# A change to a kernel

A Trainium2 kernel in raw Bass. Each change is traced through the code before it is run; then its result is given, and at the end why.

## The inputs

From the reference program:

~~~python
kernel_name = 'mk_xattn_ffn_d4_seqx_r8_6b9866'
~~~

The reference program's inputs, by name, type and shape:

~~~text
x: float32 [32, 56, 128]
ctx_512: float32 [32, 1500, 64]
L0_xattn_Wq: float32 [128, 1024]
L0_xattn_Wk: float32 [64, 1024]
L0_xattn_Wv: float32 [64, 1024]
L0_xattn_Wo: float32 [1024, 128]
L0_xattn_bo: float32 [128]
L0_ffn_Wgate: float32 [128, 8]
L0_ffn_bgate: float32 [8]
L0_ffn_W1: float32 [8, 128, 256]
L0_ffn_b1: float32 [8, 256]
L0_ffn_W2: float32 [8, 128, 256]
L0_ffn_b2: float32 [8, 256]
L0_ffn_Wg: float32 [8, 256, 256]
L0_ffn_bg: float32 [8, 256]
L0_ffn_Wl: float32 [8, 256, 256]
L0_ffn_bl: float32 [8, 256]
L0_ffn_W3: float32 [8, 256, 128]
L0_ffn_b3: float32 [8, 128]
L1_xattn_Wq: float32 [128, 128]
L1_xattn_Wkv: float32 [256, 64]
L1_xattn_Wo: float32 [128, 128]
L1_ffn_rhs: float32 [128, 128]
L2_xattn_Wq: float32 [128, 128]
L2_xattn_bq: float32 [128]
L2_xattn_Wk: float32 [64, 128]
L2_xattn_bk: float32 [128]
L2_xattn_Wv: float32 [64, 128]
L2_xattn_bv: float32 [128]
L2_xattn_Wo: float32 [128, 128]
L2_xattn_bo: float32 [128]
L2_ffn_w_freq_real: float32 [128, 128]
L2_ffn_w_freq_imag: float32 [128, 128]
L2_ffn_bias: float32 [128]
L3_xattn_ln1_g: float32 [128]
L3_xattn_ln1_b: float32 [128]
L3_xattn_ln2_g: float32 [128]
L3_xattn_ln2_b: float32 [128]
L3_xattn_a1_wq: float32 [16, 128, 32]
L3_xattn_a1_wk: float32 [16, 128, 32]
L3_xattn_a1_wv: float32 [16, 128, 32]
L3_xattn_a1_li1_w: float32 [512, 128]
L3_xattn_a1_li1_b: float32 [128]
L3_xattn_a1_lnx_g: float32 [128]
L3_xattn_a1_lnx_b: float32 [128]
L3_xattn_a1_lny_g: float32 [128]
L3_xattn_a1_lny_b: float32 [128]
L3_xattn_a1_ln3_g: float32 [128]
L3_xattn_a1_ln3_b: float32 [128]
L3_xattn_a1_li2_w: float32 [128, 512]
L3_xattn_a1_li2_b: float32 [512]
L3_xattn_a1_li3_w: float32 [512, 128]
L3_xattn_a1_li3_b: float32 [128]
L3_xattn_a2_wq: float32 [16, 128, 32]
L3_xattn_a2_wk: float32 [16, 64, 32]
L3_xattn_a2_wv: float32 [16, 64, 32]
L3_xattn_a2_li1_w: float32 [512, 128]
L3_xattn_a2_li1_b: float32 [128]
L3_xattn_a2_lnx_g: float32 [128]
L3_xattn_a2_lnx_b: float32 [128]
L3_xattn_a2_lny_g: float32 [64]
L3_xattn_a2_lny_b: float32 [64]
L3_xattn_a2_ln3_g: float32 [128]
L3_xattn_a2_ln3_b: float32 [128]
L3_xattn_a2_li2_w: float32 [128, 512]
L3_xattn_a2_li2_b: float32 [512]
L3_xattn_a2_li3_w: float32 [512, 128]
L3_xattn_a2_li3_b: float32 [128]
L3_ffn_router_w: float32 [16, 128]
L3_ffn_router_b: float32 [16]
L3_ffn_w1: float32 [512, 128]
L3_ffn_b1: float32 [512]
L3_ffn_w2: float32 [128, 512]
L3_ffn_b2: float32 [128]
~~~

## The kernel

This version passes the check below. Parts that the changes do not touch are left out, as marked.

~~~python
from contextlib import ExitStack
import concourse.bass as bass
from concourse import mybir
F32 = mybir.dt.float32
BF16 = mybir.dt.bfloat16
ALU = mybir.AluOpType
ACT = mybir.ActivationFunctionType
AX = mybir.AxisListType
B, NQ, D = 32, 56, 128
NP = B // 2
M, C = 1500, 64
KT, KP = 12, 125
H = 16
HQ = H * NQ
# ... lines 15 to 20 stand in the diff
    def __init__(self, new_sem):
        self.new_sem = new_sem
        self.q = {e: [] for e in ("pe", "act", "dve", "pool", "sp")}
        self.pending = {e: [] for e in self.q}
        self.seen = {e: {} for e in self.q}
        self.dma_count = {}
        self.stores = []
        self.era = 0
        self.start_era("in")
    def start_era(self, name):
        self.sem = {e: self.new_sem(f"{name}_{e}") for e in ("pe", "act", "dve", "pool")}
        self.count = {e: 0 for e in self.sem}
    def put(self, e, fn, *waits, sig=True):
        need = []
        if e == "pool" and self.count[e]:
            waits += ([(self.sem[e], self.count[e])],)
        for w in self.pending[e] + list(waits):
            for s, v in (w if isinstance(w, list) else [w]):
                if self.seen[e].get(s.name, 0) < v:
                    self.seen[e][s.name] = v
                    need.append((s, v))
        self.pending[e] = []
        if not sig:
            self.q[e].append((need, fn, None, 0))
            return []
        self.count[e] += 1
        self.q[e].append((need, fn, self.sem[e], 1))
        return [(self.sem[e], self.count[e])]
    def dma(self, sem, out, in_, *waits, e="sp"):
        need = []
        for w in self.pending[e] + list(waits):
            for s, v in w:
                if self.seen[e].get(s.name, 0) < v:
                    self.seen[e][s.name] = v
                    need.append((s, v))
        self.pending[e] = []
        self.dma_count[sem.name] = self.dma_count.get(sem.name, 0) + 16
        self.q[e].append((need, lambda g: g.dma_start(out, in_), sem, 16))
        return [(sem, self.dma_count[sem.name])]
    def all_done(self):
        return [(self.sem[e], self.count[e]) for e in self.sem if self.count[e]]
    def fence(self):
        done = self.all_done()
        for e in self.pending:
            self.pending[e] = self.pending[e] + [done]
# ... lines 66 to 72 left out
def build(nc, a, out):
    with ExitStack() as ctx:
        def sb(name, shape, dt=F32):
            return ctx.enter_context(nc.sbuf_tensor(name, shape, dt))
        def sem(name):
            return ctx.enter_context(nc.semaphore(name))
        P = Prog(sem)
        put = P.put
        def mm(o, l, r, start, stop, *w, sig=True):
            return put("pe", lambda g: g.matmul(o, l, r, start=start, stop=stop, skip_group_check=True), *w, sig=sig)
        def tr(o, i, idn, *w, sig=True):
            return put("pe", lambda g: g.transpose(o, i, idn), *w, sig=sig)
        def act(o, i, f, *w, bias=0.0, scale=1.0):
            return put("act", lambda g: g.activation(o, i, f, bias=bias, scale=scale), *w)
        def tt(e, o, x, y, op, *w):
            return put(e, lambda g: g.tensor_tensor(o, x, y, op), *w)
        def ts(o, x, s1, s2, op0, op1, *w, e="dve"):
            if s2 is None:
                return put(e, lambda g: g.tensor_scalar(o, x, s1, None, op0), *w)
            return put(e, lambda g: g.tensor_scalar(o, x, s1, s2, op0, op1), *w)
        def stt(o, x, s, y, op0, op1, *w):
            return put("dve", lambda g: g.scalar_tensor_tensor(out=o, in0=x, scalar=s, in1=y, op0=op0, op1=op1), *w)
        def red(o, x, op, *w, negate=False, mag=False):
            return put("dve", lambda g: g.tensor_reduce(o, x, AX.X, op, negate=negate, apply_absolute_value=mag), *w)
        def cp(e, o, x, *w):
            if e == "act":
                return act(o, x, ACT.Copy, *w)
            return put(e, lambda g: g.tensor_copy(o, x), *w)
        def zero(e, o, v=0.0):
            return put(e, lambda g: g.memset(o, v))
        ps = ctx.enter_context(nc.psum_tensor("ps", [128, 4096], F32))
        def bank(k, n=512):
            return ps[:, 512 * k:512 * k + n]
        x = sb("x", [128, NP, D])
        xn = sb("xn", [128, NP, D])
        xT = sb("xT", [128, NP * 128])
        idf = sb("idf", [128, 128])
        idb = sb("idb", [128, 128], BF16)
        one = sb("one", [128, 128])
        crow = sb("crow", [1, 128])
# ... lines 113 to 117 left out
        mhalf = sb("mhalf", [128, NP])
        small = sb("small", [128, 64])
        big = sb("big", [128, 21504])
        wa = sb("wa", [128, H * 128])
        wb = sb("wb", [128, H * 128])
        wst = sb("wst", [128, 6144])
        Qh = big[:, 0:7168].bitcast(BF16).rearrange("p (b n) -> p b n", b=HB)
        Ql = big[:, 7168:14336].bitcast(BF16).rearrange("p (b n) -> p b n", b=HB)
        O = big[:, 14336:21504].rearrange("p (b j c) -> p b j c", b=HB, j=NJ)
        cTs = sb("cTs", [128, 2 * M])
        cT = [cTs[:, M * i:M * i + M] for i in range(2)]
        cx = sb("cx", [128, 7608])
        cs = [cx[:, 750 * i:750 * i + 750].bitcast(BF16) for i in range(3)]
        chx = [cx[0:67, 2250 + 750 * i:3000 + 750 * i].bitcast(BF16) for i in range(2)]
        cn = [cx[0:KP, 3750 + 768 * i:4518 + 768 * i].rearrange("p (t c) -> p t c", t=KT) for i in range(2)]
        cnb = [cx[0:KP, 5286 + 774 * i:6060 + 774 * i].bitcast(BF16).rearrange("p (t c) -> p t c", t=KT) for i in range(3)]
# ... lines 134 to 139 stand in the diff
        rden = [sb(f"rden{i}", [128, NJ]) for i in range(2)]
        s_in = sem("s_in")
        s_w = sem("s_w")
        s_e = [sem("s_e0"), sem("s_e1")]
# ... lines 144 to 150 stand in the diff
        free = [[] for _ in range(8)]
        turn = [0]
        def take():
            k = turn[0] % 8
            turn[0] += 1
            return k, free[k]
        def evac_e(n):
            return "act" if n % 2 else "dve"
        zx = zero("dve", x[:, :, :])
        zm = zero("pool", mhalf[:, :], -0.5)
        zo = zero("pool", one[:, :], 1.0)
# ... lines 162 to 196 left out
        def tok8(t, c):
            return t[:, 512 * c:512 * c + 512].rearrange("p (b q) -> p b q", q=64)[:, :, 0:NQ]
        def q8(k):
            return bank(k, 448).rearrange("p (b q) -> p b q", q=NQ)
        def fold(n, nd, wq, wk, wv, wo, dup, ready):
# ... lines 202 to 215 left out
            for h0 in range(0, H, 4):
                k, w = take()
                for h in range(h0, h0 + 4):
                    t = mm(bank(k)[0:n, 128 * (h - h0):128 * (h - h0) + 128], wv[0:nd, h, :], wo[0:nd, h, :], True, True,
                           w, ready, sig=(h == h0 + 3))
# ... lines 221 to 223 left out
        def load_w(names, ready=[]):
            views, at, t = [], 0, []
            for name in names:
                d, h, n = a[name].shape
                v = wst[0:d, at:at + h * n].rearrange("d (h n) -> d h n", h=h)
                at += h * n
                t = P.dma(s_w, v, a[name], ready)
                views.append(v)
            return views, t
        def rows_in(names):
            at, t, o = 0, [], []
            for name in names:
                n = a[name].shape[1]
                t = P.dma(s_w, rowb[0:1, at:at + n], a[name])
                o.append(rowb[0:1, at:at + n])
                at += n
# ... lines 240 to 436 stand in the diff
            for k in range(8):
                free[k] = []
        ctxN, ctxT = a["ctxN"], a["ctxT"]
        (wq, wk, wv), tw = load_w(["L0q", "L0k", "L0v"])
        wo0 = big[0:64, 0:2048].rearrange("d (h n) -> d h n", h=H)
        P.dma(s_w, wo0, a["L0o"])
        tw = P.dma(s_w, crow[:, :], a["L0bo"])
        n = layernorm(x, xn)
# ... lines 445 to 451 stand in the diff
        tri = wst[:, 4224:4224 + 64].rearrange("p (i j) -> p i j", i=E)
        P.dma(s_w, tri, a["tri8"])
        b3 = wst[0:E, 4352:4480]
        P.dma(s_w, b3, a["b3"])
        ebias = wst[:, 4480:4480 + 64].rearrange("p (e k) -> p e k", e=E)
        tw = P.dma(s_w, ebias, a["ebias"])
        ew = [wst[:, 0:2048], wst[:, 2048:4096]]
        ew3 = [wst[:, 4608:4864], wst[:, 4864:5120]]
# ... lines 460 to 466 left out
        def rank_sel(val, nb, ne, top, tri_, sel, ready, g1, g2):
# ... lines 468 to 470 left out
            for p in range(nb):
                t1 = tt("dve", g1[:, p], vj[:, p], vi[:, p], ALU.is_ge, ready)
                t2 = tt("dve", g2[:, p], vj[:, p], vi[:, p], ALU.is_gt, ready)
                t1 = tt("dve", g1[:, p], g1[:, p], tri_, ALU.mult, t1)
                t2 = tt("dve", g1[:, p], g1[:, p], g2[:, p], ALU.max, t1, t2)
# ... lines 476 to 489 left out
        free[k] = t
        t_s = rank_sel(lg, NP, E, 2, tri, sel, t, g1, g2)
        t1 = red(small[:, 0:NP], lg, ALU.max, t)
        t1 = tt("dve", lg, lg, small[:, 0:NP].unsqueeze(2).broadcast_to([128, NP, E]), ALU.subtract, t1, t_s)
        t1 = act(lg, lg, ACT.Exp, t1)
        t1 = tt("dve", comb, lg, sel, ALU.mult, t1, t_s)
        t2 = red(small[:, 16:16 + NP], comb, ALU.add, t1)
        t2 = put("dve", lambda g: g.reciprocal(small[:, 32:32 + NP], small[:, 16:16 + NP]), t2)
        t_c = tt("dve", comb, comb, small[:, 32:32 + NP].unsqueeze(2).broadcast_to([128, NP, E]), ALU.mult, t2)
        for g4 in range(4):
            k, w = take()
            for q in range(4):
                t = tr(bank(k)[0:E, 128 * q:128 * q + 128], comb[:, 4 * g4 + q, :], idf[:, :], w, t_c, sig=(q == 3))
            free[k] = cp("act", combT[:, 512 * g4:512 * g4 + 512], bank(k)[0:E, :], t)
        t_ct = free[k]
        t_acc = {}
        for p in range(NP):
            k, w = take()
            t = mm(bank(k, 128), combT[:, 128 * p:128 * p + 128], b3, True, True, w, t_ct)
            free[k] = t_acc[p] = tt("dve", x[:, p, :], x[:, p, :], bank(k, 128), ALU.add, t)
        z1 = [big[:, 0:896], big[:, 896:1792]]
        zz = [big[:, 1792:2688], big[:, 2688:3584]]
# ... lines 512 to 517 stand in the diff
            s = e % 2
            w1 = ew[s][:, 0:256]
            w2 = ew[s][:, 256:512]
            wg = ew[s][:, 512:1024].rearrange("p (k n) -> p k n", k=2)
            wl = ew[s][:, 1024:1536].rearrange("p (k n) -> p k n", k=2)
# ... lines 523 to 528 stand in the diff
                    cols = slice(128 * f, 128 * f + 128)
                    half = slice(448 * f, 448 * f + 448)
                    k1, w = take()
                    t1 = mm(bank(k1, 448), w1[:, cols], tok8(xT, c), True, True, w, te[e])
                    k2, w = take()
                    t2 = mm(bank(k2, 448), w2[:, cols], tok8(xT, c), True, True, w)
                    free[k1] = act(z1[u][:, half], bank(k1, 448), ACT.Identity, t1, z_use[u], bias=ebias[:, e, f:f + 1])
                    free[k2] = stt(zz[u][:, half], bank(k2, 448), ebias[:, e, 2 + f:3 + f], z1[u][:, half],
                                   ALU.add, ALU.mult, t2, free[k1], z_use[u])
                    t_zf += free[k2]
                t_o = []
                for f in range(2):
                    cols = slice(128 * f, 128 * f + 128)
                    half = slice(448 * f, 448 * f + 448)
                    k1, w = take()
                    for i in range(2):
                        t1 = mm(bank(k1, 448), wg[:, i, cols], zz[u][:, 448 * i:448 * i + 448], i == 0, i == 1,
                                w, t_zf[0:i + 1], sig=(i == 1))
                    k2, w = take()
                    for i in range(2):
                        t2 = mm(bank(k2, 448), wl[:, i, cols], zz[u][:, 448 * i:448 * i + 448], i == 0, i == 1,
                                w, sig=(i == 1))
                    ta = act(sg[u][:, half], bank(k1, 448), ACT.Sigmoid, t1, o_use[u], bias=ebias[:, e, 4 + f:5 + f])
                    tb = stt(sg[u][:, half], bank(k1, 448), ebias[:, e, 4 + f:5 + f], sg[u][:, half], ALU.add, ALU.mult, ta)
# ... lines 553 to 560 left out
                for q in range(4):
                    p = 4 * c + q
                    for i in range(2):
                        t = mm(bank(k)[:, 128 * q:128 * q + 128], oo[u][:, 512 * i + 128 * q:512 * i + 128 * q + 128],
                               w3[:, i, :], i == 0, i == 1, w, t_o, sig=(i == 1))
                    if q == 3:
                        o_use[u] = t
                        te_use = t
                for q in range(4):
                    p = 4 * c + q
                    t_acc[p] = stt(x[:, p, :], bank(k)[:, 128 * q:128 * q + 128], comb[:, p, e:e + 1], x[:, p, :],
                                   ALU.mult, ALU.add, o_use[u], t_acc[p])
                    r += t_acc[p]
# ... lines 574 to 579 stand in the diff
        tw = P.dma(s_w, wo1, a["L1o"])
        t0 = zero("pool", crow[:, :])
        n = layernorm(x, xn)
# ... lines 583 to 589 stand in the diff
        qf = big[:, 0:2048].rearrange("p (b d) -> p b d", b=NP)
        xq = big[:, 2048:3072].bitcast(BF16)
        rq = wst[:, 128:256]
        rqb = wst[:, 256:320].bitcast(BF16)
        dg = wst[:, 384:512]
        rsb = wst[:, 512:640]
        amax = small[:, 0:17]
        scl = small[:, 17:34]
        inv = small[:, 34:51]
        t1 = red(amax[:, 0:NP], xn[:, :, :], ALU.max, sum(n, []), mag=True)
        t2 = red(amax[:, 16:17], rT, ALU.max, tw, mag=True)
        t = ts(scl, amax, 1e-12, 1.0 / 127.0, ALU.max, ALU.mult, t1, t2)
# ... lines 602 to 612 left out
        free[k] = t_r
# ... lines 614 to 617 left out
        free[k] = t_b
# ... lines 619 to 624 left out
        (wq, wk, wv), tw = load_w(["L2q", "L2k", "L2v"])
# ... lines 626 to 629 left out
        (bo2,), tw = rows_in(["L2bo"])
        n = layernorm(x, xn)
        transpose_all(xn, n, (xT, None, None))
        fold(64, 8, wq, wk, wv, wo2, True, tw)
        k, w = take()
        for h in range(H):
            for r in range(2):
                t = mm(bank(k)[64 * r:64 * r + 64, h:h + 1], wk[0:8, h, :], bqv[:, 0, h:h + 1], True, True, w, tw)
        qbias = small[:, 0:H]
        free[k] = cp("dve", qbias, bank(k, H), t)
        k, w = take()
        mm(bank(k, 128)[0:1], one[0:1, 0:1], bo2, True, False, w, sig=False)
        for h in range(H):
# ... lines 643 to 649 stand in the diff
        P.dma(s_w, wf, a["wfreq"])
        tw = P.dma(s_w, crow[:, :], a["L2bias"])
        n = layernorm(x, xn)
        t_x = transpose_all(xn, n, (xT, None, None))
        tq = wst[:, 640:896].rearrange("p (k n) -> p k n", k=2)
        mat = wst[:, 896:1024]
        cosm, sinm, nsin = dft[:, 0, :], dft[:, 1, :], dft[:, 2, :]
        k, w = take()
        mm(bank(k, 128), wf[:, 0, :], cosm, True, False, w, tw)
        mm(bank(k, 128), wf[:, 1, :], sinm, False, True)
        mm(bank(k)[:, 128:256], wf[:, 0, :], sinm, True, False)
        nw = ts(wst[:, 1024:1152], wf[:, 1, :], -1.0, None, ALU.mult, None, tw)
        t = mm(bank(k)[:, 128:256], wst[:, 1024:1152], cosm, False, True, nw)
        t = ts(tq, bank(k, 256).rearrange("p (k n) -> p k n", k=2), 1.0 / 128.0, None, ALU.mult, None, t)
        free[k] = t
        k, w = take()
        mm(bank(k, 128), tq[:, 0, :], cosm, True, False, w, t)
        t = mm(bank(k, 128), tq[:, 1, :], sinm, False, True)
        free[k] = t_m = cp("act", mat, bank(k, 128), t)
        for p in range(NP):
            k, w = take()
# ... lines 671 to 718 stand in the diff
        xn2 = sb("xn2", [128, NP, D])
        load_v("L3vec", vec[:, :])
        gb = cx[:, 2048:2816].rearrange("p (k n) -> p k n", k=6)
        tw = load_v("L3bc", gb)
        Lx = cx[:, 0:2048].rearrange("p (b d) -> p b d", b=NP)
        yb = xn
        yTt = cTs[:, 0:2048]
        def affine(buf, g, b, ready):
            done = []
            for p in range(NP):
                t = tt("pool", buf[:, p, :], buf[:, p, :], g, ALU.mult, ready[p], tw)
                done.append(tt("pool", buf[:, p, :], buf[:, p, :], b, ALU.add, t))
            return done
        def mlp(src, dst, v0, l2, l3, brow, twm):
# ... lines 733 to 735 left out
            zs = [zero("pool", h) for h in hid]
# ... lines 737 to 755 left out
        (wq, wk, wv), _ = load_w(["a1q", "a1k", "a1v"])
        woa = big[0:32, 0:2048].rearrange("d (h n) -> d h n", h=H)
        P.dma(s_w, woa, a["a1o"])
        (a1b1, a1b3, a2b1, a2b3), tw = rows_in(["a1b1", "a1b3", "a2b1", "a2b3"])
# ... lines 760 to 774 left out
        tw = P.dma(s_w, maskt, a["mask"])
# ... lines 776 to 780 left out
        OT = [big[:, 17024 + 2048 * i:17024 + 2048 * i + 2048].rearrange("c (h q) -> c h q", h=H) for i in range(2)]
        zs = [zero("pool", o) for o in OT]
        OT_use = [[], []]
        for b0 in range(0, B, HB):
# ... lines 785 to 852 left out
        tw = P.dma(s_w, l3, a["a1l3"])
# ... lines 854 to 857 left out
        layer("L3f")
        (wq, wk, wv), tw = load_w(["a2q", "a2k", "a2v"])
        woa = big[0:32, 0:2048].rearrange("d (h n) -> d h n", h=H)
        tw = P.dma(s_w, woa, a["a2o"])
        n = layernorm(Lx, xn2)
        n = affine(xn2, gb[:, 4, :], gb[:, 5, :], n)
        P.fence()
        for p in range(NP):
            tt("pool", x[:, p, :], x[:, p, :], xn2[:, p, :], ALU.add)
        cp("act", crow[:, :], a2b1)
        n = layernorm(xn2, xn)
# ... lines 869 to 875 stand in the diff
        tw = P.dma(s_w, l3, a["a2l3"])
        for p in range(NP):
            t = tt("pool", x[:, p, :], x[:, p, :], xn2[:, p, :], ALU.add)
        P.pending["dve"].append(t)
        mlp(xn2, x, 12, l2, l3, a2b3, tw)
        layer("L4")
        rw = wst[:, 0:16]
        P.dma(s_w, rw, a["routerT"])
        f1 = wst[:, 128:640].rearrange("p (m n) -> p m n", m=4)
        P.dma(s_w, f1, a["w1T"])
        f2 = wst[:, 640:1152].rearrange("p (m n) -> p m n", m=4)
# ... lines 887 to 895 left out
        tw = P.dma(s_w, rbr, a["routerb"])
# ... lines 897 to 909 left out
        free[k] = t
# ... lines 911 to 926 left out
        zs = [zero("pool", h) for h in hid]
# ... lines 928 to 984 left out
    def rows(w, d):
        return w.reshape(H, d, w.shape[1]).transpose(1, 0, 2)
# ... lines 987 to 1026 left out
    zero = np.zeros(128, np.float32)
# ... lines 1028 to 1057 left out
~~~

## The check

Each version is built for the chip and then run in the instruction-level simulator with its race detector on. The run must end, and the outputs must be finite and agree with the reference within bounds. A version can fail by a data race, a semaphore race, a deadlock, NaN or inf, wrong values, a read of memory that it has not written, or a refusal by the build. The simulator fills memory that was never written with NaN and refuses most reads of bytes that still belong to an earlier tile.

## Change 1, to the kernel above

~~~diff
--- before.py
+++ after.py
@@ -15,6 +15,7 @@
 NJ = HQ // 128
 HB = 16
 EPS = 1e-5
+ACT_J = ()
 E, F = 8, 256
 RND = 12582912.0
 class Prog:
@@ -134,6 +135,8 @@
         pf = [wst[:, HQ * i:HQ * i + HQ] for i in range(3)]
         pl = [wst[:, 2688 + 448 * i:3136 + 448 * i].bitcast(BF16) for i in range(3)]
         raw = [wst[:, 4032 + 903 * i:4935 + 903 * i].rearrange("p (j c) -> p j c", j=NJ) for i in range(2)]
+        mb = cTs
+        mf = cTs
         mx = [sb(f"mx{i}", [128, NJ, 3]) for i in range(2)]
         nm = [sb(f"nm{i}", [128, 3, NJ]) for i in range(2)]
         m3 = [sb(f"m3{i}", [128, NJ, 3], BF16) for i in range(2)]
@@ -144,7 +147,7 @@
         s_cT = [sem("s_cT0"), sem("s_cT1")]
         s_cn = [sem("s_cn0"), sem("s_cn1")]
         s_sT = [sem("s_sT0"), sem("s_sT1")]
-        s_sn = [sem("s_sn0"), sem("s_sn1")]
+        s_sn = [sem("s_sn0"), sem("s_sn1"), sem("s_sn2")]
         s_out = sem("s_out")
         yT = nc.dram_tensor("ynT", [B, C, M], F32).ap()
         yN = nc.dram_tensor("ynN", [B, KP, KT * C], F32).ap()
@@ -240,197 +243,231 @@
             return o, t
         wbv = wb[:, :].rearrange("p (h n) -> p h n", h=H)
         wav = wa[:, :].rearrange("p (h n) -> p h n", h=H)
-        def cross(name, scale, srcN, srcT, qsrc, add_to, bias=None):
-            def project(b0):
-                for c in range(HB // 8):
-                    for h in range(H):
-                        k, w = take()
-                        t = mm(bank(k, 448), wav[:, h, :], tok8(qsrc, b0 // 8 + c), True, True, w)
-                        o = slice(8 * c, 8 * c + 8), slice(NQ * h, NQ * h + NQ)
-                        bq = 0.0 if bias is None else bias[:, h:h + 1]
-                        t1 = act(Qh[:, o[0], o[1]], q8(k), ACT.Identity, t, bias=bq)
-                        bl = 0.0 if bias is None else bias[0:64, h:h + 1]
-                        t2 = stt(Ql[0:64, o[0], o[1]], q8(k)[0:64], bl, Qh[0:64, o[0], o[1]],
-                                 ALU.add, ALU.subtract, t, t1)
-                        free[k] = t1 + t2
-            def attend(b0):
-                cT_free, cn_free = [[], []], [[], []]
-                cs_use, chx_use = [[], [], []], [[], []]
-                cnb_use = [[], [], []]
-                t_cT, t_cn, t_cs, t_cl, t_chx, t_cnb, t_cnl = {}, {}, {}, {}, {}, {}, {}
-                s1_free = [[], []]
-                s2_free = [[], [], []]
-                n1, n2 = [0], [0]
-                t_max, t_nm, t_m3, t_rows = {}, {}, {}, {}
-                pf_free = [[], [], []]
-                t_exp, t_pl, t_pv = {}, {}, {}
-                pv_free = []
-                raw_free = [[], []]
-                def load(k):
-                    s = k % 2
-                    P.dma(s_cT[s], cT[s][0:64, :], srcT[b0 + k], cT_free[s])
-                    t_cT[k] = P.dma(s_cT[s], cT[s][64:128, :], srcT[b0 + k], cT_free[s])
-                    t_cn[k] = P.dma(s_cn[s], cn[s][:, :, :].rearrange("p t c -> p (t c)"), srcN[b0 + k], cn_free[s])
-                def cast_a(k):
-                    s, u = k % 2, k % 3
-                    t_cs[k] = act(cs[u], cT[s], ACT.Copy, t_cT[k], cs_use[u])
-                    t_cl[k] = tt("pool", cs[u][64:128, :], cT[s][64:128, :], cs[u][64:128, :], ALU.subtract, t_cs[k])
-                def cast_b(k):
-                    s = k % 2
-                    t_chx[k] = act(chx[s][0:64, :], cT[s][0:64, :], ACT.Copy, t_cT[k], chx_use[s])
-                    cT_free[s] = t_chx[k] + t_cl[k]
-                def cast_c(k):
-                    s, u = k % 2, k % 3
-                    t_cnb[k] = act(cnb[u][:, :, 0:C], cn[s][:, :, :], ACT.Copy, t_cn[k], cnb_use[u])
-                    t_cnl[k] = tt("pool", cnb[u][:, :, C + 1:], cn[s][:, :, :], cnb[u][:, :, 0:C], ALU.subtract, t_cnb[k])
-                    cn_free[s] = t_cnl[k]
-                def chunk(k, n):
-                    j, c = n // 3, n % 3
-                    s = n1[0] % 2
-                    n1[0] += 1
-                    t = mm(bank(s, 500), Qh[:, k, 128 * j:128 * j + 128], cs[k % 3][:, 500 * c:500 * c + 500], True, True,
-                           s1_free[s], t_cl[k])
-                    s1_free[s] = t_max[k] = red(mx[k % 2][:, j, c:c + 1], bank(s, 500), ALU.max, t)
-                def maxima(k):
-                    s = k % 2
-                    q = nm[s]
-                    t = red(q[:, 0, :], mx[s][:, :, :], ALU.max, t_max[k], t_m3.get(k - 2, []), negate=True)
-                    for n in range(3):
-                        t = put("pool", lambda g, n=n: g.tensor_copy(m3[s][:, :, n], q[:, n, :]), t, t_rows.get(k - 2, []))
-                        if n < 2:
-                            t = tt("pool", q[:, n + 1, :], q[:, n, :], m3[s][:, :, n], ALU.subtract, t)
-                    t_m3[k] = t
-                def rows(k):
-                    done = []
-                    for j0, j1 in ((0, 4), (4, NJ)):
-                        s = n2[0] % 3
-                        n2[0] += 1
-                        for j in range(j0, j1):
-                            t = mm(bank(2 + s)[64:67, 128 * (j - j0):128 * (j - j0) + 128], m3[k % 2][:, j, :], idb[:, :],
-                                   True, True, s2_free[s], t_m3[k], sig=(j == j1 - 1))
-                        s2_free[s] = cp("act", Ql[64:67, k, 128 * j0:128 * j1], bank(2 + s)[64:67, 0:128 * (j1 - j0)], t)
-                        done += s2_free[s]
-                        t_rows[k] = t
-                    return done
-                t_neg = {}
-                def scores(T):
-                    k, t = divmod(T, KT)
-                    u, r = k % 3, T % 3
-                    done = []
-                    for hf in range(2):
-                        s = n2[0] % 3
-                        n2[0] += 1
-                        cols = slice(448 * hf, 448 * hf + 448)
-                        keys = slice(KP * t, KP * t + KP)
-                        mm(bank(2 + s, 448)[0:KP], cs[u][:, keys], Qh[:, k, cols], True, False,
-                           s2_free[s], t_cl[k], sig=False)
-                        w = mm(bank(2 + s, 448)[0:KP], chx[k % 2][:, keys], Ql[0:67, k, cols], False, True, t_neg[k], t_chx[k])
-                        if t == KT - 1:
-                            cs_use[u] = chx_use[k % 2] = w
-                        s2_free[s] = act(pf[r][0:KP, cols], bank(2 + s, 448)[0:KP], ACT.Exp, w, pf_free[r], scale=scale)
-                        done += s2_free[s]
-                    t_exp[T] = done
-                def rest(T):
-                    r = T % 3
-                    t_pl[T] = tt("dve", pl[r][0:KP, :], pf[r][0:KP, :], pf[r][0:KP, :].bitcast(BF16)[:, 1::2],
-                                 ALU.subtract, t_exp[T], pf_free[r])
-                def pv(T):
-                    k, t = divmod(T, KT)
-                    u, r = k % 3, T % 3
-                    ph = pf[r][0:KP, :].bitcast(BF16)[:, 1::2]
-                    for j in range(NJ):
-                        o = bank(5 + j // 3)
-                        at = 129 * (j % 3)
-                        cols = slice(128 * j, 128 * j + 128)
-                        mm(o[:, at:at + 129], ph[:, cols], cnb[u][:, t, :], t == 0 and j % 3 == 0, False,
-                           pv_free, t_pl[T], t_cnl[k], sig=False)
-                        w = mm(o[:, at:at + 65], pl[r][0:KP, cols], cnb[u][:, t, 0:65], False, t == KT - 1,
-                               sig=(j == NJ - 1))
-                    pf_free[r] = w
-                    t_pv[T] = w
-                    if t == KT - 1:
-                        cnb_use[u] = w
-                def finish(k):
-                    s = k % 2
-                    done = []
-                    for g in range(3):
-                        n = min(3, NJ - 3 * g)
-                        done += cp("act", raw[s][:, 3 * g:3 * g + n, :].rearrange("p j c -> p (j c)"),
-                                   bank(5 + g, 129 * n), t_pv[KT * k + KT - 1], raw_free[s])
-                    pv_free[:] = done
-                    t = put("dve", lambda g: g.reciprocal(rden[s][:, :], raw[s][:, :, C]), done, raw_free[s])
-                    t1 = tt("pool", O[:, k, :, :], raw[s][:, :, 0:C], raw[s][:, :, C + 1:], ALU.add, done)
-                    t2 = tt("pool", O[:, k, :, :], O[:, k, :, :], rden[s][:, :].unsqueeze(2).broadcast_to([128, NJ, C]),
-                            ALU.mult, t, t1)
-                    raw_free[s] = t2
-                for T in range(-26, KT * HB + 3):
-                    for k in range(HB):
-                        if T == KT * k - 26:
-                            load(k)
-                        if T == KT * k - 23:
-                            cast_a(k)
-                        if T == KT * k - 10:
-                            cast_b(k)
-                        if T == KT * k - 19:
-                            cast_c(k)
-                        if T == KT * k - 3:
-                            maxima(k)
-                        if T == KT * k - 2:
-                            t_neg[k] = rows(k)
-                        if T == KT * k + KT + 2:
-                            finish(k)
-                    if 0 <= T < KT * HB:
-                        scores(T)
-                    for k in range(HB):
-                        for n in range(21):
-                            if T == KT * k - 16 + n * KT // 21:
-                                chunk(k, n)
-                    if 0 <= T - 1 < KT * HB:
-                        rest(T - 1)
-                    if 0 <= T - 2 < KT * HB:
-                        pv(T - 2)
-            def gather(b0):
-                oT = [wst[0:64, 0:2048], wst[0:64, 2048:4096]]
-                zs = [zero("pool", o) for o in oT]
-                o_free = [[], []]
-                n = 0
-                for pp in range(HB // 2):
-                    ob = oT[pp % 2].rearrange("c (h q) -> c h q", h=H)
-                    t_o = []
-                    for r in range(2):
-                        ka = 2 * (n % 3)
-                        n += 1
-                        w = free[ka] + free[ka + 1]
-                        for j in range(NJ):
-                            t = tr(ps[0:64, 512 * ka + 128 * j:512 * ka + 128 * j + 128], O[:, 2 * pp + r, j, :], idf[:, :],
-                                   w, sig=(j == NJ - 1))
-                        e = evac_e(r)
-                        t_o += cp(e, ob[:, :, 64 * r:64 * r + NQ],
-                                  ps[0:64, 512 * ka:512 * ka + HQ].rearrange("c (h q) -> c h q", h=H),
-                                  t, zs[pp % 2], o_free[pp % 2])
-                        free[ka] = free[ka + 1] = t_o
-                    k = 6 + pp % 2
-                    p = b0 // 2 + pp
-                    mm(bank(k, 128), one[0:1, :], crow[0:1, :], True, False, free[k], sig=False)
-                    for h in range(H):
-                        t = mm(bank(k, 128), ob[:, h, :], wbv[0:64, h, :], False, h == H - 1, t_o, sig=(h == H - 1))
-                    o_free[pp % 2] = t
-                    free[k] = tt("dve", add_to[:, p, :], add_to[:, p, :], bank(k, 128), ALU.add, t)
+        def cross(scale, srcN, srcT, qsrc, add_to, bias=None):
             for k in range(3):
                 if k < 2:
                     zero("pool", chx[k][64:67, :], 1.0)
                 zero("pool", cnb[k][:, :, C:C + 1], 1.0)
-            for b0 in range(0, B, HB):
-                project(b0)
-                P.fence()
-                attend(b0)
-                P.fence()
-                for k in range(8):
-                    free[k] = []
-                gather(b0)
-                P.fence()
-                for k in range(8):
-                    free[k] = []
+            ob = xn[0:64, :, :].rearrange("c p d -> c (p d)").rearrange("c (h q) -> c h q", h=H)
+            t_ob = zero("pool", ob)
+            def project_mm(c, h, k, w):
+                return mm(bank(k, 448), wav[:, h, :], tok8(qsrc, c), True, True, w)
+            def project_split(c, h, k, t, w):
+                at = 8 * (c % 2)
+                o = slice(at, at + 8), slice(NQ * h, NQ * h + NQ)
+                bq = 0.0 if bias is None else bias[:, h:h + 1]
+                t1 = act(Qh[:, o[0], o[1]], q8(k), ACT.Identity, t, w, bias=bq)
+                bl = 0.0 if bias is None else bias[0:64, h:h + 1]
+                t2 = stt(Ql[0:64, o[0], o[1]], q8(k)[0:64], bl, Qh[0:64, o[0], o[1]],
+                         ALU.add, ALU.subtract, t, t1, w)
+                return t1 + t2
+            t_proj = {}
+            for h in range(H):
+                k, w = take()
+                t_proj[0] = free[k] = project_split(0, h, k, project_mm(0, h, k, w), [])
+            P.fence()
+            for k in range(8):
+                free[k] = []
+            cT_free, cn_free = [[], []], [[], []]
+            cs_use, chx_use, cnb_use = [[], [], []], [[], []], [[], [], []]
+            t_cT, t_cn, t_cs, t_cl, t_chx, t_cnb, t_cnl = {}, {}, {}, {}, {}, {}, {}
+            s1_free, s2_free = [[], []], [[], [], []]
+            n1, n2 = [0], [0]
+            t_max, t_m3, t_rows, t_neg = {}, {}, {}, {}
+            pf_free = [[], [], []]
+            t_exp, t_pl, t_pv, t_last, t_fin, t_gone = {}, {}, {}, {}, {}, {}
+            pv_free = []
+            raw_free = [[], []]
+            def load(k):
+                s = k % 2
+                P.dma(s_cT[s], cT[s][0:64, :], srcT[k], cT_free[s])
+                t_cT[k] = P.dma(s_cT[s], cT[s][64:128, :], srcT[k], cT_free[s])
+                t_cn[k] = P.dma(s_cn[s], cn[s].rearrange("p t c -> p (t c)"), srcN[k], cn_free[s])
+            def cast_a(k):
+                s, u = k % 2, k % 3
+                t_cs[k] = act(cs[u], cT[s], ACT.Copy, t_cT[k], cs_use[u])
+                t_cl[k] = tt("pool", cs[u][64:128, :], cT[s][64:128, :], cs[u][64:128, :], ALU.subtract, t_cs[k])
+            def cast_b(k):
+                s = k % 2
+                t_chx[k] = act(chx[s][0:64, :], cT[s][0:64, :], ACT.Copy, t_cT[k], chx_use[s])
+                cT_free[s] = t_chx[k] + t_cl[k]
+            def cast_c(k):
+                s, u = k % 2, k % 3
+                t_cnb[k] = act(cnb[u][:, :, 0:C], cn[s], ACT.Copy, t_cn[k], cnb_use[u])
+                t_cnl[k] = tt("pool", cnb[u][:, :, C + 1:], cn[s], cnb[u][:, :, 0:C], ALU.subtract, t_cnb[k])
+                cn_free[s] = t_cnl[k]
+            def chunk(k, n):
+                j, c = n // 3, n % 3
+                s = n1[0] % 2
+                n1[0] += 1
+                t = mm(bank(s, 500), Qh[:, k % HB, 128 * j:128 * j + 128], cs[k % 3][:, 500 * c:500 * c + 500], True, True,
+                       s1_free[s], t_cl[k], t_proj[k // 8])
+                if j in ACT_J:
+                    s1_free[s] = act(mb[:, c, :], bank(s, 500), ACT.Copy, t, mb_free)
+                    if c == 2:
+                        ta = tt("dve", mf[:, :, 0:250], mb[:, :, 0:250], mb[:, :, 250:500], ALU.max, s1_free[s], mf_free)
+                        mb_free[:] = ta
+                        tb = tt("dve", mf[:, :, 250:376], mf[:, :, 0:126], mf[:, :, 124:250], ALU.max, ta)
+                        t_max[k] = red(mx[k % 2][:, j, :], mf[:, :, 250:376], ALU.max, tb)
+                        mf_free[:] = t_max[k]
+                else:
+                    s1_free[s] = t_max[k] = red(mx[k % 2][:, j, c:c + 1], bank(s, 500), ALU.max, t)
+            mb_free, mf_free = [], []
+            def maxima(k):
+                s = k % 2
+                q = nm[s]
+                t = red(q[:, 0, :], mx[s][:, :, :], ALU.max, t_max[k], t_m3.get(k - 2, []), negate=True)
+                for n in range(3):
+                    t = put("pool", lambda g, n=n: g.tensor_copy(m3[s][:, :, n], q[:, n, :]), t, t_rows.get(k - 2, []))
+                    if n < 2:
+                        t = tt("pool", q[:, n + 1, :], q[:, n, :], m3[s][:, :, n], ALU.subtract, t)
+                t_m3[k] = t
+            def rows(k):
+                done = []
+                for j0, j1 in ((0, 4), (4, NJ)):
+                    s = n2[0] % 3
+                    n2[0] += 1
+                    for j in range(j0, j1):
+                        t = mm(bank(2 + s)[64:67, 128 * (j - j0):128 * (j - j0) + 128], m3[k % 2][:, j, :], idb[:, :],
+                               True, True, s2_free[s], t_m3[k], sig=(j == j1 - 1))
+                    s2_free[s] = cp("act", Ql[64:67, k % HB, 128 * j0:128 * j1], bank(2 + s)[64:67, 0:128 * (j1 - j0)],
+                                    t, t_last.get(k - HB, []))
+                    done += s2_free[s]
+                    t_rows[k] = t
+                t_neg[k] = done
+            def scores(T):
+                k, t = divmod(T, KT)
+                u, r = k % 3, T % 3
+                done = []
+                for hf in range(2):
+                    s = n2[0] % 3
+                    n2[0] += 1
+                    cols = slice(448 * hf, 448 * hf + 448)
+                    keys = slice(KP * t, KP * t + KP)
+                    mm(bank(2 + s, 448)[0:KP], cs[u][:, keys], Qh[:, k % HB, cols], True, False,
+                       s2_free[s], t_cl[k], t_proj[k // 8], sig=False)
+                    w = mm(bank(2 + s, 448)[0:KP], chx[k % 2][:, keys], Ql[0:67, k % HB, cols], False, True,
+                           t_neg[k], t_chx[k])
+                    if t == KT - 1:
+                        cs_use[u] = chx_use[k % 2] = t_last[k] = w
+                    s2_free[s] = act(pf[r][0:KP, cols], bank(2 + s, 448)[0:KP], ACT.Exp, w, pf_free[r], scale=scale)
+                    done += s2_free[s]
+                t_exp[T] = done
+            def rest(T):
+                r = T % 3
+                t_pl[T] = tt("dve", pl[r][0:KP, :], pf[r][0:KP, :], pf[r][0:KP, :].bitcast(BF16)[:, 1::2],
+                             ALU.subtract, t_exp[T], pf_free[r])
+            def pv(T):
+                k, t = divmod(T, KT)
+                u, r = k % 3, T % 3
+                ph = pf[r][0:KP, :].bitcast(BF16)[:, 1::2]
+                first = t == 0
+                for j in range(NJ):
+                    cols = slice(128 * j, 128 * j + 128)
+                    at = 2560 + 129 * j
+                    n = min(129, 3072 - at) if at < 3072 else 129
+                    mm(ps[:, at:at + n], ph[:, cols], cnb[u][:, t, 0:n], first and j == 0, False,
+                       pv_free, t_pl[T], t_cnl[k], sig=False)
+                    if n < 129:
+                        mm(ps[:, at + n:at + 129], ph[:, cols], cnb[u][:, t, n:129], first, False, sig=False)
+                    w = mm(ps[:, at:at + 65], pl[r][0:KP, cols], cnb[u][:, t, 0:65], False, t == KT - 1,
+                           sig=(j == NJ - 1))
+                pf_free[r] = w
+                t_pv[T] = w
+                if t == KT - 1:
+                    cnb_use[u] = w
+            def finish(k):
+                s = k % 2
+                done = cp("act", raw[s].rearrange("p j c -> p (j c)"), ps[:, 2560:2560 + 129 * NJ],
+                          t_pv[KT * k + KT - 1], raw_free[s])
+                pv_free[:] = done
+                t = put("dve", lambda g: g.reciprocal(rden[s][:, :], raw[s][:, :, C]), done, raw_free[s])
+                t1 = tt("pool", O[:, k % HB, :, :], raw[s][:, :, 0:C], raw[s][:, :, C + 1:], ALU.add, done,
+                        t_gone.get(k - HB, []))
+                t2 = tt("pool", O[:, k % HB, :, :], O[:, k % HB, :, :],
+                        rden[s][:, :].unsqueeze(2).broadcast_to([128, NJ, C]), ALU.mult, t, t1)
+                raw_free[s] = t_fin[k] = t2
+            def between():
+                f7 = []
+                ob_use = []
+                t_y = {}
+                for c in range(4):
+                    while c > 0 and 8 * c - 1 not in t_last:
+                        yield
+                    if c < 3:
+                        for h in range(H):
+                            t = project_mm(c + 1, h, 7, f7)
+                            yield
+                            f7 = project_split(c + 1, h, 7, t, t_last.get(8 * c - 1, []))
+                            t_proj[c + 1] = f7
+                            yield
+                    for p in range(4 * c - 4, 4 * c) if c < 3 else range(4 * c - 4, 16):
+                        if p < 0:
+                            continue
+                        t_o = []
+                        for r in range(2):
+                            k = 2 * p + r
+                            while k not in t_fin:
+                                yield
+                            for j0, j1 in ((0, 4), (4, NJ)):
+                                for j in range(j0, j1):
+                                    t = tr(bank(7)[0:64, 128 * (j - j0):128 * (j - j0) + 128], O[:, k % HB, j, :], idf[:, :],
+                                           f7, t_fin[k], sig=(j == j1 - 1))
+                                yield
+                                v = bank(7)[0:64]
+                                if j0 == 0:
+                                    parts = [(0, 9, 0, NQ, 0), (9, 10, 0, 8, 504)]
+                                else:
+                                    parts = [(9, 10, 8, NQ, 0), (10, H, 0, NQ, 48)]
+                                f7 = []
+                                for h0, h1, q0, q1, at in parts:
+                                    n = (h1 - h0) * (q1 - q0)
+                                    f7 += cp("act", ob[:, h0:h1, 64 * r + q0:64 * r + q1],
+                                             v[:, at:at + n].rearrange("c (h q) -> c h q", h=h1 - h0), t, t_ob, ob_use)
+                                t_o += f7
+                                yield
+                            t_gone[k] = t
+                        mm(bank(7, 128), one[0:1, :], crow[0:1, :], True, False, f7, sig=False)
+                        for h in range(H):
+                            t = mm(bank(7, 128), ob[:, h, :], wbv[0:64, h, :], False, h == H - 1, t_o, sig=(h == H - 1))
+                        ob_use = t
+                        yield
+                        f7 = tt("dve", add_to[:, p, :], add_to[:, p, :], bank(7, 128), ALU.add, t)
+                        yield
+            bg = between()
+            for T in range(-26, KT * B + 3):
+                for k in range(B):
+                    if T == KT * k - 26:
+                        load(k)
+                    if T == KT * k - 23:
+                        cast_a(k)
+                    if T == KT * k - 10:
+                        cast_b(k)
+                    if T == KT * k - 19:
+                        cast_c(k)
+                    if T == KT * k - 3:
+                        maxima(k)
+                    if T == KT * k - 2:
+                        rows(k)
+                    if T == KT * k + KT + 2:
+                        finish(k)
+                if 0 <= T < KT * B:
+                    scores(T)
+                for k in range(B):
+                    for n in range(21):
+                        if T == KT * k - 16 + n * KT // 21:
+                            chunk(k, n)
+                if 0 <= T - 1 < KT * B:
+                    rest(T - 1)
+                if 0 <= T - 2 < KT * B:
+                    pv(T - 2)
+                if T >= 0:
+                    next(bg, None)
+            for _ in bg:
+                pass
+            P.fence()
+            for k in range(8):
+                free[k] = []
         def layer(name):
             P.fence()
             P.start_era(name)
@@ -445,7 +482,7 @@
         transpose_all(xn, n, (xT, None, None))
         fold(64, 64, wq, wk, wv, wo0, True, tw)
         layer("L0a")
-        cross("L0", 64 ** -0.5, ctxN, ctxT, xT, x)
+        cross(64 ** -0.5, ctxN, ctxT, xT, x)
         gw = wst[:, 4096:4104]
         P.dma(s_w, gw, a["Wgate"])
         P.dma(s_w, crow[0:1, 0:E], a["bgate"])
@@ -512,6 +549,49 @@
         sg = [big[:, 3584:4480], big[:, 4480:5376]]
         oo = [big[:, 5376:6400], big[:, 6400:7424]]
         t_z = [zero("pool", o) for o in oo]
+        bcx = [wst[:, 5120:5184], wst[:, 5184:5248]]
+        P.dma(s_w, bcx[0], a["a2lyg"])
+        t_bc = P.dma(s_w, bcx[1], a["a2lyb"])
+        at3 = [15360 + 1600 * i for i in range(3)]
+        ns = [big[0:KP, o:o + 768].rearrange("p (t c) -> p t c", c=C) for o in at3]
+        nsq = [big[0:KP, o + 768:o + 1536].rearrange("p (t c) -> p t c", c=C) for o in at3]
+        nst = [big[0:KP, o + 1536:o + 1600].rearrange("p (k t) -> p k t", k=4)[:, :, 0:KT] for o in at3]
+        nT = [cT[i][0:64] for i in range(2)]
+        ncn_free, sn, sT, n_use = [[], []], [[], [], []], [[], []], [[], [], []]
+        t_l, t_sq, t_n = {}, {}, {}
+        def norm_load(b):
+            s = b % 2
+            t_l[b] = P.dma(s_cn[s], cn[s].rearrange("p t c -> p (t c)"), ctxN[b], ncn_free[s])
+        def norm_a(b):
+            s, u = b % 2, b % 3
+            v, q = ns[u], nst[u]
+            t = red(q[:, 0, :], cn[s], ALU.add, t_l[b], t_n.get(b - 3, []))
+            t = ts(q[:, 1, :], q[:, 0, :], -1.0 / C, None, ALU.mult, None, t)
+            t = tt("dve", v, cn[s], q[:, 1, :].unsqueeze(2).broadcast_to([KP, KT, C]), ALU.add, t, sn[u], n_use[u])
+            ncn_free[s] = t
+            t_sq[b] = act(nsq[u], v, ACT.Square, t)
+        def norm_b(b):
+            u = b % 3
+            v, q = ns[u], nst[u]
+            t = red(q[:, 2, :], nsq[u], ALU.add, t_sq[b])
+            t = ts(q[:, 2, :], q[:, 2, :], 1.0 / C, EPS, ALU.mult, ALU.add, t)
+            t = tt("pool", q[:, 3, :], q[:, 2, :], mhalf[0:KP, 0:KT], ALU.pow, t)
+            t = tt("pool", v, v, q[:, 3, :].unsqueeze(2).broadcast_to([KP, KT, C]), ALU.mult, t)
+            t = tt("pool", v, v, bcx[0][0:KP].unsqueeze(1).broadcast_to([KP, KT, C]), ALU.mult, t, t_bc)
+            t_n[b] = tt("pool", v, v, bcx[1][0:KP].unsqueeze(1).broadcast_to([KP, KT, C]), ALU.add, t)
+        def norm_c(b):
+            s, u = b % 2, b % 3
+            sn[u] = P.dma(s_sn[u], yN[b], ns[u].rearrange("p t c -> p (t c)"), t_n[b])
+            done = []
+            for g in range(3):
+                k, w = take()
+                for i in range(4):
+                    t = tr(bank(k)[0:64, KP * i:KP * i + KP], ns[u][:, 4 * g + i, :], idf[0:KP, 0:KP], w, t_n[b], sig=(i == 3))
+                free[k] = cp("act", nT[s][:, 500 * g:500 * g + 500], bank(k, 500)[0:64], t, sT[s])
+                done += free[k]
+            n_use[u] = t
+            sT[s] = P.dma(s_sT[s], yT[b], nT[s], done)
+        norm_load(0)
         z_use, o_use = [[], []], [[], []]
         step = 0
         for e in range(E):
@@ -523,6 +603,13 @@
             w3 = ew3[s].rearrange("p (k n) -> p k n", k=2)
             for c in range(4):
                 u = step % 2
+                if step + 1 < B:
+                    norm_load(step + 1)
+                norm_a(step)
+                if step >= 1:
+                    norm_b(step - 1)
+                if step >= 2:
+                    norm_c(step - 2)
                 step += 1
                 t_zf = []
                 for f in range(2):
@@ -574,6 +661,10 @@
                 free[k] = r
             if e + 2 < E:
                 te[e + 2] = load_e(e + 2, te_use)
+        norm_b(B - 1)
+        norm_c(B - 2)
+        norm_c(B - 1)
+        stored = sum(sn + sT, [])
         layer("L1a")
         (wq, wk, wv), tw = load_w(["L1q", "L1k", "L1v"])
         wo1 = big[0:8, 0:2048].rearrange("d (h n) -> d h n", h=H)
@@ -583,7 +674,7 @@
         transpose_all(xn, n, (xT, None, None))
         fold(64, 8, wq, wk, wv, wo1, True, tw)
         layer("L1b")
-        cross("L1", 8 ** -0.5, ctxN, ctxT, xT, x)
+        cross(8 ** -0.5, ctxN, ctxT, xT, x)
         rT = wst[:, 0:128]
         tw = P.dma(s_w, rT, a["rhsT"])
         n = layernorm(x, xn)
@@ -643,7 +734,7 @@
             t = mm(bank(k, 128)[0:1], bqv[:, 1, h:h + 1], wo2[:, h, :], False, h == H - 1)
         free[k] = cp("dve", crow[:, :], bank(k, 128)[0:1], t)
         layer("L2b")
-        cross("L2", 8 ** -0.5, ctxN, ctxT, xT, x, bias=qbias)
+        cross(8 ** -0.5, ctxN, ctxT, xT, x, bias=qbias)
         dft = wst[:, 0:384].rearrange("p (k n) -> p k n", k=3)
         P.dma(s_w, dft, a["dft"])
         wf = wst[:, 384:640].rearrange("p (k n) -> p k n", k=2)
@@ -671,48 +762,8 @@
             mm(bank(k, 128), one[0:1, :], crow[:, :], True, False, w, tw, sig=False)
             t = mm(bank(k, 128), xT[:, 128 * p:128 * p + 128], mat, False, True, t_x, t_m)
             free[k] = tt("dve", x[:, p, :], x[:, p, :], bank(k, 128), ALU.add, t)
-        layer("L3n")
-        bc = wst[:, 0:256].rearrange("p (k c) -> p k c", k=4)[:, 0:2, :]
-        bcx = [wst[:, 0:64], wst[:, 64:128]]
-        P.dma(s_w, bcx[0], a["a2lyg"])
-        tw = P.dma(s_w, bcx[1], a["a2lyb"])
-        ns = [big[0:KP, 4096 * i:4096 * i + 768].rearrange("p (t c) -> p t c", c=C) for i in range(2)]
-        nsq = [big[0:KP, 4096 * i + 768:4096 * i + 1536].rearrange("p (t c) -> p t c", c=C) for i in range(2)]
-        nT = [big[0:64, 4096 * i + 1536:4096 * i + 1536 + M] for i in range(2)]
-        nst = [big[0:KP, 4096 * i + 3072:4096 * i + 3072 + 64].rearrange("p (k t) -> p k t", k=4)[:, :, 0:KT] for i in range(2)]
-        cn_free, sn, sT, n_use = [[], []], [[], []], [[], []], [[], []]
-        for k in range(8):
-            free[k] = []
-        mh12 = mhalf[0:KP, 0:KT]
-        for b in range(B):
-            s = b % 2
-            t_l = P.dma(s_cn[s], cn[s][:, :, :].rearrange("p t c -> p (t c)"), ctxN[b], cn_free[s])
-            v, v2, q = ns[s], nsq[s], nst[s]
-            t = red(q[:, 0, :], cn[s][:, :, :], ALU.add, t_l)
-            t = ts(q[:, 1, :], q[:, 0, :], -1.0 / C, None, ALU.mult, None, t)
-            t_v = tt("dve", v, cn[s][:, :, :], q[:, 1, :].unsqueeze(2).broadcast_to([KP, KT, C]), ALU.add, t, sn[s], n_use[s])
-            cn_free[s] = t_v
-            t = act(v2, v, ACT.Square, t_v)
-            t = red(q[:, 2, :], v2, ALU.add, t)
-            t = ts(q[:, 2, :], q[:, 2, :], 1.0 / C, EPS, ALU.mult, ALU.add, t)
-            t = tt("pool", q[:, 3, :], q[:, 2, :], mh12, ALU.pow, t)
-            t = tt("pool", v, v, q[:, 3, :].unsqueeze(2).broadcast_to([KP, KT, C]), ALU.mult, t)
-            t = tt("pool", v, v, bcx[0][0:KP].unsqueeze(1).broadcast_to([KP, KT, C]), ALU.mult, t, tw)
-            t = tt("pool", v, v, bcx[1][0:KP].unsqueeze(1).broadcast_to([KP, KT, C]), ALU.add, t)
-            sn[s] = P.dma(s_sn[s], yN[b], v.rearrange("p t c -> p (t c)"), t)
-            kb = 4 * s
-            for i in range(KT):
-                o = ps[0:64, 512 * kb + 512 * (i // 4) + KP * (i % 4):512 * kb + 512 * (i // 4) + KP * (i % 4) + KP]
-                t_t = tr(o, v[:, i, :], idf[0:KP, 0:KP], t, free[kb], sig=(i == KT - 1))
-            n_use[s] = t_t
-            src = ps[0:64, 512 * kb:512 * kb + 1536].rearrange("c (g n) -> c g n", g=3)[:, :, 0:500]
-            free[kb] = cp("act", nT[s].rearrange("c (g n) -> c g n", g=3), src, t_t, sT[s])
-            sT[s] = P.dma(s_sT[s], yT[b], nT[s], free[kb])
-        stored = sum(sn + sT, [])
-        P.stores = stored
         layer("L3a")
-        for e in ("sp", "act", "pool", "dve"):
-            P.pending[e].append(stored)
+        P.pending["sp"].append(stored)
         def load_v(name, tile):
             return P.dma(s_w, tile, a[name])
         vec = sb("vec", [128, 32])
@@ -869,7 +920,7 @@
         transpose_all(xn, n, (xT, vec[:, 10:11], vec[:, 11:12]))
         fold(64, 32, wq, wk, wv, woa, True, tw)
         layer("L3h")
-        cross("L3", 32 ** -0.5, yN, yT, xT, xn2)
+        cross(32 ** -0.5, yN, yT, xT, xn2)
         l2 = wst[:, 0:512].rearrange("p (m n) -> p m n", m=4)
         l3 = wst[:, 512:1024].rearrange("p (m n) -> p m n", m=4)
         P.dma(s_w, l2, a["a2l2"])
~~~

### Trace

1. The hunks in order.
 - `ACT_J = ()` is new. `mb = cTs` and `mf = cTs` are aliases.
 - `s_sn` grows from two semaphores to three.
 - `cross` becomes one pass over B=32. It uses banks 0-1 for chunks, 2-4 for scores and rows, ps columns 2560..3462 for PV, and bank 7 for a generator `between`. `ob` lives in `xn[0:64]`.
 - Four call sites of `cross` lose the name argument.
 - The expert section gains `bcx` (wst 5120:5248, on `s_w`), `ns/nsq/nst` (big 15360..20159), `nT` in `cTs`, and the stores to yN and yT.
 - The tail calls `norm_b(31)`, `norm_c(30)` and `norm_c(31)`, then sets `stored`.
 - The `L3n` block goes, and `stored` is now pended only on "sp" at L3a.

2. `ACT_J` and the aliases: `if j in ACT_J` is never true, so `mb[:, c, :]` is never evaluated. Closed.

3. PV layout. NJ=7 and `at = 2560 + 129*j`.
 - For j=3, at=2947 and n=min(129,125)=125. The other 4 columns go to 3072..3075.
 - For j=4, at=3076. For j=6 the end is 3463, below 3584. The pl matmul for j=3 covers 2947..3011, inside bank 5.
 - Is each bank's bit state cleared once? Bank 5 is cleared by `first and j == 0`. Bank 6 is cleared by the 4-column piece, `start=first`, which is the first matmul into bank 6. Later pieces at t=0 find clear bits and overwrite, as the Trainium skill's PSUM page describes.
 - `finish` reads both banks on ACT after `t_pv`, and the next `pv` waits `pv_free`, issued later in the same T. No fault.

4. The generator's timing, one `next` per T from 0.
 - c=0 uses 32 yields, T=0..31. `chunk(8,0)` comes at T=80, so `t_proj[1]` is complete.
 - c=1 waits for `t_last[7]`, set at T=95. It projects during 95..126, and `chunk(16,0)` is at 176.
 - Pairs p=0..3 take ten yields each, 127..166.
 - c=2 starts at 191 and projects until 222, and `chunk(24,0)` is at 272. Pairs 4..7 end at 262.
 - c=3 runs p=8..15. `finish(31)` is at T=386, the last trip, and `for _ in bg` drains the rest. The `while` loops end.

5. Slot reuse of Qh, Ql and O.
 - Projection c+1=2 writes slots 0..7 and waits `t_last[7]`. TensorE completes in order, so the earlier chunk and score reads are done.
 - `rows` waits `t_last.get(k - HB)`.
 - `finish(16)` at T=206 waits `t_gone[0]`, set near T=131. `finish(24)` at 302 waits `t_gone[8]`, set before 262. Closed by those gets.

6. Bank 7 and `ob`.
 - The split's ACT read is followed by a DVE read that waits `t1`, so the two readers do not meet. The next matmul waits `f7`.
 - The copy parts: 9*56=504 columns plus 8 makes 512. Then 48+6*56=384, which is three transposes of 128.
 - `ob` is zeroed by pool (`t_ob`), the copies wait `ob_use`, and columns 56..63 of each half remain zero. The indices agree.

7. The normalisation pipeline inside the expert loop.
 - step 0: `norm_load(1)`, `norm_a(0)`. step 1: `norm_load(2)`, which waits `ncn_free[0]`, then `norm_a(1)`, `norm_b(0)`. step 2 adds `norm_c(0)`.
 - `norm_a(3)` waits `sn[0]`, `n_use[0]` and `t_n[0]`.
 - step 31: `norm_a(31)` waits the yN store of batch 28, and `norm_c(29)` runs. The tail runs `norm_c(30)` and `norm_c(31)`.
 - Within the loop each `s_sn` and `s_sT` value is waited before the next DMA on it. The steady state is ordered.

8. `bcx` on `s_w`. Both DMAs carry no wait. The tri, b3 and ebias loads give `tw`, and the gate's wait on that value presumably falls in left-out lines. Can the `bcx` increments fill that count early? No printed line holds SP between them. The DMA page warns that two in-flight DMAs on one semaphore can pass a lower wait early. The consumer and any hold on SP are in left-out lines, so this stays a possible semaphore race. Whether hidden tiles also sit at wst 5120 or in big above 15360 is not shown.

9. Who waits for the last stores? The loop waits on `sn` only from `norm_a`, so stores 29, 30 and 31 of yN are never waited there. `sT` is waited only by `norm_c(b+2)`, so yT stores 30 and 31 are unwaited too. `stored = sum(sn + sT, [])` holds the tokens, and the only printed use is `P.pending["sp"].append(stored)` after `layer("L3a")`.

10. What runs before L3a? First `layer("L1a")`, `layer("L1b")` and `cross` for L1. Does a fence cover the stores? `all_done` lists `self.sem[e]` for pe, act, dve and pool only. `s_sn` and `s_sT` are not in it. `start_era` adds no wait.

11. Follow the buffers into the L1 cross.
 - `load(0)` issues `P.dma(s_cT[0], cT[0][0:64, :], srcT[0], cT_free[0])` with `cT_free[0]` empty. That overwrites `cTs[0:64, 0:1500]`, the source `nT[0]` of the yT store of batch 30. `load(1)` does the same to `nT[1]`, batch 31.
 - Both DMAs are on SP, but the DMA page states that nothing but a completion semaphore orders DMAs, even on one queue: an earlier DMA's reads are only bounded per SDMA engine, and nothing orders the 16 engines.
 - `finish(k)` writes O in big 14336..21503 on Pool, with waits on `done` and an empty `t_gone`. The ns tiles at 15360, 16960 and 18560 lie inside. Their stores 30, 31 and 29 read them with `s_sn` increments that Pool never waits for, directly or through another engine.
 - In the old code the stores were pended on sp, act, pool and dve right after the normalisation. The move took the stores two layers earlier and left the wait behind.

12. The DRAM side: yN and yT are read in the L3 cross by SP loads, after the sp pending wait at L3a. That direction is ordered. `xn` as scratch is rewritten by `layernorm` before later printed uses.

13. Weighing. Projection, PV banks, bank 7 and the slot rotation close. The `bcx` count on `s_w` is possible but rests on left-out lines. The unwaited last stores against the L1 cross's DMA into `cT` and Pool's writes to O hold on every schedule as missing order, though much work lies between them in time. The forecast is a data race on big or cTs, with a semaphore race on `s_w` as the second candidate.

Verdict before the run: it fails with a data race (chance of passing: 27 in 100).

### Result

The version failed with a semaphore race.

~~~text
SemaphoreRace: PE (I-12103) waits for semaphore $105 s_w >= 160, which can be met by SP (I-260) (incremented it to 96), SP (I-261) (incremented it to 112), SP (I-262) (incremented it to 128), SP (I-263) (incremented it to 144), SP (I-264) (incremented it to 160) and also by SP (I-262) (incremented it to 128), SP (I-263) (incremented it to 144), SP (I-264) (incremented it to 160), SP (I-269) (incremented it to 176), SP (I-270) (incremented it to 192): on hardware the wait may pass after either.
~~~

## Trying a fix

Step 8 found it. PE waits for `s_w >= 160`, the `tw` of `ebias`, I-264. By count, I-269 and I-270 are the unheld `bcx` loads (176, 192). Issued ahead of `ebias`, they make `tw` 192, so the wait counts them.

~~~diff
--- before.py
+++ after.py
@@ -492,5 +492,8 @@
         P.dma(s_w, b3, a["b3"])
         ebias = wst[:, 4480:4480 + 64].rearrange("p (e k) -> p e k", e=E)
-        tw = P.dma(s_w, ebias, a["ebias"])
+        bcx = [wst[:, 5120:5184], wst[:, 5184:5248]]
+        P.dma(s_w, bcx[0], a["a2lyg"])
+        P.dma(s_w, bcx[1], a["a2lyb"])
+        tw = t_bc = P.dma(s_w, ebias, a["ebias"])
         ew = [wst[:, 0:2048], wst[:, 2048:4096]]
         ew3 = [wst[:, 4608:4864], wst[:, 4864:5120]]
@@ -550,7 +553,4 @@
         oo = [big[:, 5376:6400], big[:, 6400:7424]]
         t_z = [zero("pool", o) for o in oo]
-        bcx = [wst[:, 5120:5184], wst[:, 5184:5248]]
-        P.dma(s_w, bcx[0], a["a2lyg"])
-        t_bc = P.dma(s_w, bcx[1], a["a2lyb"])
         at3 = [15360 + 1600 * i for i in range(3)]
         ns = [big[0:KP, o:o + 768].rearrange("p (t c) -> p t c", c=C) for o in at3]
~~~

The wait becomes `s_w >= 192`, and the next printed `s_w` loads follow the fence of `layer("L1a")`. Space and final count stay the same. The remaining risk is the last stores of steps 9 to 11: later SP loads write after earlier reads of the same ring, which likely covers `cT` and, through the loads' completions, Pool's writes to `O`. Hidden tiles in `wst`, `big` or `cTs` could still conflict. A pass is more likely than not. Chance of passing: 69 in 100.

The patched version passed the check.

The pass confirms that with `tw` at 192 the `bcx` increments belong to the count that PE waits for; the patched version was not run on a chip. The patch cures the fault. It gives up an overlap: a consumer of `tw` now waits for both `bcx` loads too, though only `norm_b` on Pool reads them. A semaphore of their own would avoid that. That the PE wait uses `tw` rests on left-out lines.

## Why change 1 failed

The deciding rule is that of a wait for at least a count, where all the increments are DMAs' of 16 each: an increment that the wait did not count is safe only when it is ordered after the wait, or after the increments that the wait counted.

Before the change these lines were protected by fences. The `bcx` loads came after `layer("L3n")`, and the next printed `s_w` loads after `ebias` came after `layer("L1a")`, whose `P.fence()` holds SP until PE is done.

A chip could be harmed. The skill page on DMA says completions of in-flight DMAs on one semaphore can fill a lower wait while an earlier DMA's data is missing.

The trace in hindsight. Step 8 found the place but left it as "a possible semaphore race", and step 13 made it only "the second candidate". Step 8 never counted `s_w`, and named only tri, b3 and ebias, omitting `gw` and the bgate row. The printed loads give 80 and then 160 for `tw`, and the two `bcx` calls carry no wait argument. That was enough to rank this first.

Steps 9 to 11 forecast a race between the last stores and the L1 cross. The patched version keeps those lines, with `stored` still pended only on "sp" at L3a, and the check passed. Within one ring a later packet's write comes after an earlier packet's read. Later SP loads spread over the same rings are thus ordered behind the stores' reads, and their completions can likely carry that order on to Pool. How the packets are spread is not printed, so this explanation is likely rather than shown. Step 11's "nothing but a completion semaphore orders DMAs" leaves this ring order out, and step 13's "hold on every schedule" was too strong.

To carry over. When a change adds DMAs on a semaphore that earlier loads already use, list the increments since the issuing engine last waited for the consumer, and test whether the new ones could replace an earlier one in a pending wait's total.
